# A change to a kernel

A Trainium2 kernel in raw Bass. Each change is traced through the code before it is run; then its result is given, and at the end why.

## The inputs

From the reference program:

~~~python
kernel_name = 'mk_macaron_d2_jaxref_r8_0cad33'
~~~

The reference program's inputs, by name, type and shape:

~~~text
L0_attn_x: float32 [4, 256, 512]
L0_attn_wq: float32 [512, 512]
L0_attn_wk: float32 [512, 128]
L0_attn_wv: float32 [512, 128]
L0_attn_wo: float32 [512, 512]
L0_ffn_gate_w: float32 [8, 512]
L0_ffn_base_w: float32 [512, 512]
L0_ffn_base_b: float32 [512]
L0_ffn_lora_A: float32 [8, 16, 512]
L0_ffn_lora_B: float32 [8, 512, 16]
L1_attn_in_proj_w: float32 [18560, 512]
L1_attn_conv_w: float32 [10240, 1, 4]
L1_attn_conv_b: float32 [10240]
L1_attn_dt_bias: float32 [128]
L1_attn_D: float32 [128]
L1_attn_norm_w: float32 [8192]
L1_attn_out_proj_w: float32 [512, 8192]
L1_ffn_W_gate: float32 [1376, 512]
L1_ffn_W_up: float32 [1376, 512]
L1_ffn_W_down: float32 [512, 1376]
~~~

## The kernel

This version passes the check below. Parts that the changes do not touch are left out, as marked.

~~~python
from contextlib import ExitStack
import numpy as np
import concourse.bass as bass
from concourse import mybir
ALU = mybir.AluOpType
ACT = mybir.ActivationFunctionType
F32 = mybir.dt.float32
F32R = mybir.dt.float32r
BF16 = mybir.dt.bfloat16
AX = mybir.AxisListType
P = 128
B, S, D = 4, 256, 512
KC = D // P
NT = B * S // P
# ... lines 15 to 18 left out
NH, NKV, HD = 32, 8, 16
NQKV = (NH + 2 * NKV) * HD
F = 1376
NF = -(-F // P)
MH, MP, NG, NST = 128, 64, 8, 128
INTER = MH * MP
TPG = INTER // NG // P
GROUP = INTER // NG
SLOTA, SLOTB = 6, 4
C_ID, C_MASK, C_NEG, C_A, C_IOTA, C_COS, C_SIN = 0, 128, 512, 640, 768, 776, 808
C_POW = 840
C_LOW = 848
C_END = 976
PX, PBC = 7, 5
CP_BC = NG * TPG * PX
CP_DT = CP_BC + NG * 2 * PBC
CP_END = CP_DT + 1
def build(nc, x_in, w0_in, b0_in, lb_in, wqkv_in, wo_in, fa_in, fb_in, ma_in, mb_in, dtw_in, chp_in, cst_in, out):
    ctx = ExitStack()
    top = [-(-nc.sbuf_base // 64) * 64]
    def place(name, shape, dt, at=None):
        size = int(np.prod(shape[1:])) * (2 if dt == BF16 else 4)
        where = top[0] if at is None else at
        t = nc.alloc_sbuf_tensor_at(name, shape, dt, offset=where)
        if at is None:
            top[0] += -(-size // 32) * 32
        assert where + size <= nc.sbuf_usable_end, name
        return t
    x = place("x", [P, NT, D], F32)
    xTh = place("xTh", [P, KC, NT * P], F32R)
    xTl = place("xTl", [P, KC, NT * P], F32R)
    cst = place("cst", [P, C_END], F32)
    chp = place("chp", [P, CP_END], F32)
    work = place("work", [P, 2, D], F32)
# ... lines 53 to 113 left out
    top[0] = region
# ... lines 115 to 118 left out
    top[0] = region
    dtt = place("dtt", [P, NT, MH], F32)
    ctok = place("ctok", [P, NT, MH], F32)
    wdt = place("wdt", [P, B, MH], F32)
    oacc_at = top[0]
    oacc = place("oacc", [P, NT, D], F32)
    csf = place("csf", [P, NT, P], F32, oacc_at)
    erow = place("erow", [P, B, P], F32, oacc_at + 4096)
    xc = place("xc", [P, 2, NT * P], F32)
    gt = place("gt", [P, 2, NT * P], F32)
    bT = place("bT", [P, NT * P], F32)
    cT = place("cT", [P, NT * P], F32)
    cbD = place("cbD", [P, NT, P], F32)
    cbO = place("cbO", [P, B, P], F32)
    xdt_at = top[0]
    xdt = place("xdt", [P, NT, P], F32)
    dA = place("dA", [P, NT, MH], F32, xdt_at)
# ... lines 136 to 142 stand in the diff
    sqt = place("sqt", [P, 512], F32)
    ss = place("ss", [P, NT], F32)
    rstd = place("rstd", [P, NT], F32)
    gpar = place("gpar", [P, 2, TPG * PX + 2 * PBC], F32)
    gc0 = place("gc0", [P, NT, 2 * TPG], F32)
    gc1 = place("gc1", [P, NT, 2], F32)
    ps = ctx.enter_context(nc.psum_tensor("ps", [P, 8, 512], F32))
    scr = nc.dram_tensor("scr_decays", (MH, NT + B, P), F32, kind="Internal").ap()
    ident = cst[:, C_ID:C_ID + P]
    tri = cst[:, C_MASK:C_MASK + P]
    ones = cst[:, C_MASK + P:C_MASK + P + 1]
    low = cst[:, C_LOW:C_LOW + P]
    def sem(name):
        return ctx.enter_context(nc.semaphore(name))
    x_in_s = [sem(f"x_loaded{t}") for t in range(NT)]
    cst_in_s = sem("constants_loaded")
    chp_s = sem("params_loaded")
# ... lines 160 to 165 left out
    x_new = sem("x_tile_updated")
    ln_var, ln_rstd, ln_norm, ln_tp, ln_hi, ln_lo = (
        sem(n) for n in ("ln_variance", "ln_rstd", "ln_normalized", "ln_transposed", "ln_hi", "ln_lo"))
# ... lines 169 to 173 left out
        sem(n) for n in ("a_projected", "a_v_ready", "a_rope_ready", "a_qk_transposed", "a_qT_ready", "a_kT_ready"))
    a_qh, a_ql, a_kh, a_kl, a_pt2 = (
        sem(n) for n in ("a_q_hi", "a_q_lo", "a_k_hi", "a_k_lo", "a_probsT_second_ready"))
    a_s, a_nm, a_exp, a_rc, a_p, a_tr, a_pt, a_pv, a_ohi, a_olo, a_o = (
        sem(n) for n in ("a_scores", "a_negmax", "a_exp", "a_recip", "a_probs", "a_probs_transposed", "a_probsT_ready",
                         "a_pv", "a_out_hi", "a_out_lo", "a_out_projected"))
    rawA_s = [sem(f"rawA_loaded{i}") for i in range(SLOTA)]
    rawB_s = [sem(f"rawB_loaded{i}") for i in range(SLOTB)]
    A_hi, A_lo, B_hi, B_lo = (sem(n) for n in ("wA_hi", "wA_lo", "wB_hi", "wB_lo"))
    f_gu, f_g, f_h, f_hh, f_hl = (
        sem(n) for n in ("f_gate_up", "f_silu", "f_hidden", "f_hidden_hi", "f_hidden_lo"))
    m_dtp, m_dts, m_dtd, m_dtt, m_dA, m_cst, m_csf, m_end, m_u, m_wdt, m_erow, m_ctt, m_ctok, m_scr = (
        sem(n) for n in ("m_dt_product", "m_dt_act", "m_dt_ready", "m_dt_transposed", "m_dA", "m_cumsum", "m_cs_ready",
                         "m_to_chunk_end", "m_chunk_end_decay", "m_end_weights", "m_start_decay", "m_cs_transposed",
                         "m_cs_tokens", "m_scratch_written"))
    m_dttok = sem("m_dt_tokens")
    m_in, m_acc, m_tap, m_conv, m_gate = (
        sem(n) for n in ("m_in_product", "m_conv_start", "m_conv_taps", "m_conv_silu", "m_gate_silu"))
    m_cb, m_cbm, m_exp, m_s, m_tr, m_xdt = (
        sem(n) for n in ("m_cb_product", "m_cb_masked", "m_exp", "m_s", "m_x_transposed", "m_xdt"))
    m_rows = [sem(f"m_rows_loaded{i}") for i in range(2)]
    m_y, m_yx, m_yg, m_yhi, m_ylo, m_sq, m_ss, m_out, m_osum = (
# ... lines 196 to 201 stand in the diff
    m_par = sem("m_params")
    out_s = sem("out_stored")
    XB = [0, 0, 8, 16, 24, 24 + NT * NG]
    A0M = 2 * 2 * NF
    A0G = A0M + 1
    NA_G = 2 + 2 * TPG
    A0F = A0G + NG * NA_G
    B0G = 2 * NF
    B0F = B0G + NG * TPG
    GCH = 2 * NA_G
    XCH = 4 + 2 * TPG
    OB = 2 * NF
    DN = [0, OB + NT * NG * TPG // 2]
    FREE = 2
    OBANK = (7, 3, 4)
    YBANK = (5, 6)
    TBANK = YBANK
    CBANK = (3, 4)
    AHEAD = 4
    def ln_tile(k, t):
        return (k, t) if t < NT else (k + 1, t - NT)
    def ln_steps(i, k):
        steps = {1 + j: (k, AHEAD + j) for j in range(NT - AHEAD)}
        if i == 0:
# ... lines 226 to 231 stand in the diff
        if v < TPG - 1:
            return g, [4 + 4 * (v + 1) + c for c in range(4)]
        return g + 1, [] if last else list(range(8))
    def step_tiles(v, last):
        if v < TPG - 2:
            return [2 + 2 * (v + 2), 3 + 2 * (v + 2)]
        if last:
            return []
        return [NA_G + i for i in (range(4) if v == TPG - 2 else (4, 5))]
# ... lines 241 to 243 left out
    def _(sp):
        xt = x_in.rearrange("b (c p) d -> p (b c) d", p=P)
        sp.dma_start(x[:, 0, :], xt[:, 0, :]).then_inc(x_in_s[0], 16)
        sp.dma_start(cst[:, :], cst_in).then_inc(cst_in_s, 16)
        for kc in range(KC):
            sp.dma_start(w0raw[:, kc, :], w0_in[:, kc, :]).then_inc(w0_s[kc], 16)
        for t in range(1, NT):
            sp.dma_start(x[:, t, :], xt[:, t, :]).then_inc(x_in_s[t], 16)
        sp.dma_start(lb_raw[:, :], lb_in).then_inc(lb_s, 16)
        sp.dma_start(bh[:, :], b0_in.partition_broadcast(P)).then_inc(b0_s, 16)
        sp.dma_start(chp[:, :], chp_in).then_inc(chp_s, 16)
        sp.dma_start(wqraw[:, :, :], wqkv_in).then_inc(wq_s, 16)
# ... lines 256 to 262 stand in the diff
            elif m >= 0:
                sp.wait_ge(f_gu, m + 1 if m < A0M else 4 * NF + m - A0F + 1)
            sp.dma_start(rawA[:, slot, :], src).then_inc(rawA_s[slot], 16)
        def load_B(n, src, g=0, per=0):
            slot, m = n % SLOTB, n - SLOTB
            if m >= B0F:
                sp.wait_ge(m_out, DN[1] + m - B0F + 1)
            elif m >= B0G or per:
                sp.wait_ge(m_out, g * (NT * per // 2) + OB + NT * ((m - B0G) // 2 + 1))
            elif m >= 0:
                sp.wait_ge(m_out, m + 1)
            sp.dma_start(rawB[:, slot, :], src).then_inc(rawB_s[slot], 16)
# ... lines 275 to 282 left out
        def mamba_A(i, g):
            src = ma_in[g * NA_G + i] if isinstance(g, int) else ma_in[bass.ds(g * NA_G + i, 1)].squeeze(0)
            load_A(A0G + i, src, g, NA_G)
        def mamba_B(i, g):
            src = mb_in[g * TPG + i] if isinstance(g, int) else mb_in[bass.ds(g * TPG + i, 1)].squeeze(0)
            load_B(B0G + i, src, g, TPG)
        def mamba_rows(v, g):
            k = g * TPG + v
            if not (isinstance(k, int) and k < 2):
                sp.wait_ge(m_y, 2 * (k - 1) + FREE)
            h = slice(2 * k, 2 * k + 2) if isinstance(k, int) else bass.ds(2 * k, 2)
            sp.dma_start(eb[:, v % 2, :, :, :], scr[h].partition_broadcast(P)).then_inc(m_rows[v % 2], 16)
        def step(v, g, last=False):
            for i in step_tiles(v, last):
                mamba_A(i, g)
            if not (last and v == TPG - 1):
                mamba_rows(*next_step(v, g))
            if v % 2 == 0 and not (last and v == TPG - 2):
                mamba_B(v + 2, g)
# ... lines 302 to 318 stand in the diff
            step(0, g + 1)
        for v in range(1, TPG):
            step(v, NG - 1, last=True)
        swiglu_loads(A0F, B0F, False)
        ot = out.rearrange("b (c p) d -> p (b c) d", p=P)
        for t in range(NT):
            sp.wait_ge(x_new, XB[5] + NT + t + 1)
            sp.dma_start(ot[:, t, :], x[:, t, :]).then_inc(out_s, 16)
        sp.wait_ge(out_s, 16 * NT)
    @block.gpsimd
    def _(pool):
# ... lines 330 to 401 left out
        def lo_A(n, g=0, per=0):
            pool.wait_ge(A_hi, g * per + n + 1)
            slot = n % SLOTA
            nc.gpsimd.tensor_tensor(wAl[:, slot, :], rawA[:, slot, :], wAh[:, slot, :].bitcast(F32),
                                    ALU.subtract).then_inc(A_lo, 1)
        def lo_B(n, g=0, per=0):
            pool.wait_ge(B_hi, g * per + n + 1)
            slot = n % SLOTB
# ... lines 410 to 414 left out
        def swiglu(i, k, a0, b0):
# ... lines 416 to 421 left out
            for s in range(2 * NF):
# ... lines 423 to 427 left out
                if s == NF and i == 0:
                    layer_rstd(k + 1, 0)
                    layer_rstd(k + 1, 1)
                if s in steps:
                    kn, t = steps[s]
# ... lines 433 to 442 stand in the diff
            pool.wait_ge(m_yg, 2 * (g * TPG + v) + p + 1 + FREE)
            half = slice(512 * p, 512 * p + 512)
            y = gt[:, v % 2, half]
            if v == 0:
                pool.wait_ge(m_ss, g + FREE)
                nc.gpsimd.tensor_tensor(sq[:, half], y, y, ALU.mult).then_inc(m_sq, 1)
            else:
                k = g * 2 * (TPG - 1) + 2 * (v - 1) + p + 1
                pool.wait_ge(m_sq, 2 * (g * TPG + v) + p + FREE)
                nc.gpsimd.tensor_tensor(sqt[:, :], y, y, ALU.mult).then_inc(m_sqt, 1)
                pool.wait_ge(m_sqt, k)
                nc.gpsimd.tensor_tensor(sq[:, half], sq[:, half], sqt[:, :], ALU.add).then_inc(m_sq, 1)
# ... lines 455 to 458 left out
        def step(v, g, last=False, first=False):
            for i in step_tiles(v, last):
                lo_A(A0G + i, g, NA_G)
            if v % 2 == 1 and not (last and v == TPG - 1):
                lo_B(B0G + v + 1, g, TPG)
                lo_B(B0G + v + 2, g, TPG)
            if last and v == TPG - 1:
                for u in range(4):
                    lo_A(A0F + u)
                lo_B(B0F)
            if v == 0 and not first:
                rstd_of(g - 1)
            square(v, g, 0)
            square(v, g, 1)
# ... lines 473 to 476 left out
        step(0, 0, first=True)
# ... lines 478 to 488 left out
    def _(act):
        def layer_hi(k, t, bank):
            act.wait_ge(ln_tp, 8 * k + t + 1)
            nc.scalar.activation(xTh[:, :, t * P:(t + 1) * P], ps[:, bank, :].rearrange("p (k t) -> p k t", k=KC),
                                 ACT.Copy).then_inc(ln_hi, 1)
        for kc in range(KC):
# ... lines 495 to 504 left out
        def hi_A(n, g=0, per=0):
            act.wait_ge(rawA_s[n % SLOTA], g * (16 * per // SLOTA) + after_slot_fill(n, SLOTA))
            nc.scalar.activation(wAh[:, n % SLOTA, :], rawA[:, n % SLOTA, :], ACT.Copy).then_inc(A_hi, 1)
        def hi_B(n, g=0, per=0):
            act.wait_ge(rawB_s[n % SLOTB], g * (16 * per // SLOTB) + after_slot_fill(n, SLOTB))
            nc.scalar.activation(wBh[:, n % SLOTB, :], rawB[:, n % SLOTB, :], ACT.Copy).then_inc(B_hi, 1)
# ... lines 511 to 600 left out
        def swiglu(i, k, a0, b0):
# ... lines 602 to 605 left out
            for s in range(2 * NF):
# ... lines 607 to 613 left out
                if n >= 2:
                    act.wait_ge(f_h, n - 1)
                nc.scalar.activation(gs[:, n % 2, :], ps[:, 2 * (n % 2), :], ACT.Silu).then_inc(f_g, 1)
                if s in steps:
                    layer_hi(*steps[s], 2 - 2 * (n % 2))
                act.wait_ge(f_h, n + 1)
                if s >= 2:
# ... lines 621 to 643 stand in the diff
            else:
                px = chp[:, bass.ds(g * (TPG * PX), TPG * PX)]
                pbc = chp[:, bass.ds(g * (2 * PBC) + CP_BC, 2 * PBC)]
            nc.scalar.activation(gpar[:, slot, 0:TPG * PX], px, ACT.Copy).then_inc(m_par, 1)
            nc.scalar.activation(gpar[:, slot, TPG * PX:], pbc, ACT.Copy).then_inc(m_par, 1)
        def fetch_starts(to, g, n):
            heads = slice(2 * TPG * g, 2 * TPG * g + n) if isinstance(g, int) else bass.ds(g * (2 * TPG), n)
            nc.scalar.activation(to[:, :, :], ctok[:, :, heads], ACT.Copy).then_inc(m_par, 1)
# ... lines 652 to 670 stand in the diff
                dst = (bT, cT)[tile][:, half]
                if not (isinstance(g, int) and g == 0):
                    act.wait_ge(m_cb, g * B)
            else:
                v = (tile - 2) // 2
# ... lines 676 to 696 stand in the diff
        def decay_exp(v, g, p):
            act.wait_ge(m_neg, 2 * (g * TPG + v) + p + 1)
            e = eb[:, v % 2, :, 4 * p:4 * p + 4, :].rearrange("p h t q -> p h (t q)")
            nc.scalar.activation(e, e, ACT.Exp, scale=-1.0).then_inc(m_exp, 1)
        def y_hi(g, v, p):
            k = g * TPG + v
            act.wait_ge(m_yg, 2 * k + p + 1 + FREE)
            act.wait_ge(m_out, g * (NT * TPG // 2) + OB + NT * (v // 2) - 4 + 4 * p)
            half = slice(512 * p, 512 * p + 512)
            nc.scalar.activation(yTh[:, v % 2, half], gt[:, v % 2, half], ACT.Copy,
                                 scale=param(0, 2 + 2 * v, 6)).then_inc(m_yhi, 1)
        def step(v, g, last=False, first=False):
# ... lines 709 to 711 left out
            slot = 0
# ... lines 713 to 760 left out
                y_hi(g, v, 1)
            gate_silu(gn, gate[1])
            decay_exp(*vn, 0)
            decay_exp(*vn, 1)
# ... lines 765 to 811 stand in the diff
        for g in range(NG - 1):
            for v in range(2, TPG):
                step(v, g)
            step(0, g + 1)
            step(1, g + 1)
# ... lines 817 to 820 left out
    def _(dve):
        count = [0]
        def link(ins):
            count[0] += 1
            ins.then_inc(dve_step, 1)
            dve.wait_ge(dve_step, count[0])
        def layer_stats(k, t):
            s = t % 2
            if k == 0:
                dve.wait_ge(x_in_s[t], 16)
            else:
                dve.wait_ge(x_new, XB[k] + t + 1)
            link(nc.vector.bn_stats(bst[:, s, :], x[:, t, :]))
            link(nc.vector.bn_aggr(bmv[:, s, :], bst[:, s, :]))
            nc.vector.tensor_scalar(brs[:, s:s + 1], bmv[:, s, 1:2], EPS, None, ALU.add).then_inc(ln_var, 1)
        def layer_norm(k, t):
            s = t % 2
            dve.wait_ge(ln_rstd, 8 * k + t + 1)
            if 8 * k + t >= 2:
                dve.wait_ge(ln_tp, 8 * k + t - 1)
            nc.vector.tensor_scalar(work[:, s, :], x[:, t, :], bmv[:, s, 0:1], brs[:, s:s + 1],
                                    ALU.subtract, ALU.mult).then_inc(ln_norm, 1)
        def layer_lo(k, t, bank):
            dve.wait_ge(ln_hi, 8 * k + t + 1)
            cols = slice(t * P, (t + 1) * P)
            nc.vector.tensor_tensor(xTl[:, :, cols], ps[:, bank, :].rearrange("p (k t) -> p k t", k=KC),
                                    xTh[:, :, cols].bitcast(F32), ALU.subtract).then_inc(ln_lo, 1)
        def layer(k, first, end, bank, update=None):
            for t in range(first, end + 2):
                if update and t < NT:
                    update(t)
                if t < NT:
                    layer_stats(k, t)
                if first <= t - 1 < NT:
                    layer_norm(k, t - 1)
                if t - 2 >= first:
                    layer_lo(k, t - 2, bank + t % 2)
# ... lines 858 to 999 left out
        def swiglu(i, k):
# ... lines 1001 to 1009 left out
            for s in range(2 * NF):
# ... lines 1011 to 1015 left out
                nc.vector.tensor_tensor(hs[:, n % 2, :], ps[:, 2 * (n % 2) + 1, :], gs[:, n % 2, :],
                                        ALU.mult).then_inc(f_h, 1)
# ... lines 1018 to 1022 left out
                if s in steps:
                    kn, t = steps[s]
                    if t % 4 < 3:
                        layer_norm(kn, t + 1)
                    if t % 4 < 2:
                        layer_stats(kn, t + 2)
                if s == NF and i == 0:
# ... lines 1030 to 1047 stand in the diff
                per = 2 * PBC
            else:
                at = (tile - 2) // 2 * PX + which
                per = TPG * PX
            if isinstance(g, int):
# ... lines 1053 to 1065 stand in the diff
                else:
                    dve.wait_ge(m_tap, 3 * n + j - 1)
                nc.vector.scalar_tensor_tensor(out=acc[:, :, j:S], in0=src[:, :, 0:S - j],
                                               scalar=param(g, c // 2, 3 - j), in1=acc[:, :, j:S],
                                               op0=ALU.mult, op1=ALU.add).then_inc(m_tap, 1)
        def mask_cb(g, b):
            bank = CBANK[b % 2]
            dve.wait_ge(m_cb, B * g + b + 1)
            same = ps[:, bank, :].rearrange("p (s q) -> p s q", s=2)[:, :, 0:P]
            nc.vector.tensor_tensor(cbD[:, 2 * b:2 * b + 2, :], same, tri.unsqueeze(1).to_broadcast([P, 2, P]), ALU.mult)
            nc.vector.tensor_copy(cbO[:, b, :], ps[:, bank, P:2 * P]).then_inc(m_cbm, 1)
        def scale_x(v, g, p):
# ... lines 1078 to 1080 left out
            src = ps[:, TBANK[p], :].rearrange("p (t h d) -> p t h d", t=4, h=2)
            nc.vector.tensor_tensor(xdt[:, 4 * p:4 * p + 4, :].rearrange("p t (h d) -> p t h d", h=2), src,
                                    dtt[:, 4 * p:4 * p + 4, h].unsqueeze(3).to_broadcast([P, 4, 2, MP]), ALU.mult)
            nc.vector.tensor_tensor(xo[:, 2 * p:2 * p + 2, :].rearrange("p t (h d) -> p t h d", h=2), src[:, 0:4:2],
                                    wdt[:, 2 * p:2 * p + 2, h].unsqueeze(3).to_broadcast([P, 2, 2, MP]),
# ... lines 1086 to 1092 stand in the diff
            w = cbO[:, 2 * p:2 * p + 2, :].rearrange("p t q -> p (t q)")
            nc.vector.tensor_tensor(e, e, w.unsqueeze(1).to_broadcast([P, 2, 2 * P]), ALU.mult)
        def decay(v, g, p):
            dve.wait_ge(m_exp, 2 * (g * TPG + v) + p + 1)
            e = eb[:, v % 2, :, 4 * p:4 * p + 4, :].rearrange("p h t q -> p h (t q)")
            w = cbD[:, 4 * p:4 * p + 4, :].rearrange("p t q -> p (t q)")
            nc.vector.tensor_tensor(e, e, w.unsqueeze(1).to_broadcast([P, 2, 4 * P]), ALU.mult).then_inc(m_s, 1)
        def skip(g, v, p):
            k = 2 * (g * TPG + v) + p
            half = slice(512 * p, 512 * p + 512)
            dve.wait_ge(m_y, k + 1 + FREE)
            nc.vector.scalar_tensor_tensor(out=xc[:, v % 2, half], in0=xc[:, v % 2, half],
                                           scalar=param(g, 2 + 2 * v, 5), in1=ps[:, YBANK[p], :], op0=ALU.mult,
                                           op1=ALU.add).then_inc(m_yx, 1)
        def gate(g, v, p):
            k = 2 * (g * TPG + v) + p
            half = slice(512 * p, 512 * p + 512)
# ... lines 1110 to 1113 left out
        def y_lo(g, v, p):
            half = slice(512 * p, 512 * p + 512)
# ... lines 1116 to 1142 left out
        def step(v, g, last=False, first=False):
# ... lines 1144 to 1180 left out
            if v % 2 == 1:
                for t in range(4 if more else NT):
                    evacuate(v, g, t)
            if more:
                decay(*vn, 0)
# ... lines 1186 to 1213 stand in the diff
        step(2, 0)
        for g in range(NG - 1):
            for v in range(3, TPG):
                step(v, g)
            for v in range(3):
# ... lines 1219 to 1223 left out
    def _(pe):
        def mm(o, l, r, start, end, **kw):
            return nc.tensor.matmul(o, l, r, start=start, stop=end, **kw)
        def product(o, lh, ll, rh, rl, start=True, end=True, **kw):
            passes = [(a, b) for l, r in ((lh, rh), (lh, rl), (ll, rh)) for a, b in zip(l, r)]
            for n, (a, b) in enumerate(passes):
                last = mm(o, a, b, start and n == 0, end and n == len(passes) - 1, **kw)
            return last
        def layer_transpose(k, t, bank, single):
            pe.wait_ge(ln_norm, 8 * k + t + 1)
            need = 8 * k + t + (0 if single else -1)
            if need >= 1:
                pe.wait_ge(ln_lo, need)
            for kc in range(KC):
                last = nc.tensor.transpose(ps[:, bank, kc * P:(kc + 1) * P], work[:, t % 2, kc * P:(kc + 1) * P], ident)
            last.then_inc(ln_tp, 1)
# ... lines 1240 to 1379 left out
        def wA(n):
            s = n % SLOTA
            v = [w[:, s, :].rearrange("p (k c) -> p k c", k=KC) for w in (wAh, wAl)]
            return [v[0][:, kc, :] for kc in range(KC)], [v[1][:, kc, :] for kc in range(KC)]
        def swiglu(i, k, a0, b0):
# ... lines 1385 to 1389 left out
            for s in range(2 * NF + 1):
                n = 2 * NF * i + s
                if s < 2 * NF:
                    half = s // NF
                    if s % NF == 0:
                        pe.wait_ge(ln_lo, 8 * k + 4 + 4 * half)
                    if s - 1 in steps:
                        kn, t = steps[s - 1]
                        pe.wait_ge(ln_lo, 8 * kn + t + 1)
                    if n >= 2:
                        pe.wait_ge(f_h, n - 1)
                    for u in range(2):
                        na = a0 + 2 * s + u
                        pe.wait_ge(A_lo, na + 1)
                        wh, wl = wA(na)
                        cols = slice(512 * half, 512 * half + 512)
                        last = product(ps[:, 2 * (n % 2) + u, :], wh, wl, [xTh[:, kc, cols] for kc in range(KC)],
                                       [xTl[:, kc, cols] for kc in range(KC)])
                        last.then_inc(f_gu, 1)
# ... lines 1409 to 1414 stand in the diff
                    if m % NF == 0 and (m > 0):
                        pe.wait_ge(x_new, XB[k] + 8 + 4)
                    pe.wait_ge(f_hl, n)
                    pe.wait_ge(B_lo, nb + 1)
                    slot = (n - 1) % 2
                    for q in range(4):
                        cols = slice(q * P, (q + 1) * P)
                        last = product(ps[:, 4 + q, :], [hh[:, slot, cols]], [hl[:, slot, cols]],
# ... lines 1423 to 1435 stand in the diff
                ptile = p // 2
                if ptile < 2 or ptile % 2 == 0:
# ... lines 1438 to 1447 stand in the diff
        def bc(g, b):
            bank = CBANK[b % 2]
# ... lines 1450 to 1456 stand in the diff
            mm(ps[:, bank, 0:256], bT[:, o:o + P], cT[:, o:o + S], True, True)
            mm(ps[:, bank, 256:384], bT[:, o + P:o + S], cT[:, o + P:o + S], True, True).then_inc(m_cb, 1)
        def transposes(v, g, p):
            k = g * TPG + v
            pe.wait_ge(m_conv, g * XCH + 4 + 2 * v + p + 1)
            if not (isinstance(k, int) and k == 0):
                pe.wait_ge(m_yx, 2 * k + p - 1 + FREE)
            for t in range(4):
                cols = slice((4 * p + t) * P, (4 * p + t + 1) * P)
# ... lines 1466 to 1486 left out
        def out_products(v, g, half, end=False):
# ... lines 1488 to 1514 left out
        def step(v, g, last=False, first=False):
# ... lines 1516 to 1520 left out
            if v % 2 == 0 and not first:
                vp, gp = (v - 1, g) if v else (TPG - 1, g - 1)
# ... lines 1523 to 1536 left out
                transposes(*next_step(v, g), 0)
                transposes(*next_step(v, g), 1)
            if v % 2 == 1:
                out_products(v, g, 0, not more)
# ... lines 1541 to 1590 stand in the diff
        for g in range(NG - 1):
            for v in range(1, TPG):
                step(v, g)
            step(0, g + 1)
# ... lines 1595 to 1615 left out
        rows = slice(k * P, (k + 1) * P)
# ... lines 1617 to 1659 left out
    chp = _np.concatenate([px.transpose(1, 0, 2).reshape(P, -1), pbc.transpose(2, 0, 1, 3).reshape(P, -1),
                           a["L1_attn_dt_bias"].reshape(P, 1)], 1)
# ... lines 1662 to 1674 left out
~~~

## The check

Each version is built for the chip and then run in the instruction-level simulator with its race detector on. The run must end, and the outputs must be finite and agree with the reference within bounds. A version can fail by a data race, a semaphore race, a deadlock, NaN or inf, wrong values, a read of memory that it has not written, or a refusal by the build. The simulator fills memory that was never written with NaN and refuses most reads of bytes that still belong to an earlier tile.

## Change 1, to the kernel above

~~~diff
--- before.py
+++ after.py
@@ -136,7 +136,8 @@
     xo = place("xo", [P, B, P], F32)
     eb_at = top[0]
     eb = place("eb", [P, 2, 2, NT + B, P], F32)
-    dts = place("dts", [P, 3, NT * P], F32, eb_at)
+    yT_at = top[0]
+    dts = place("dts", [P, 3, NT * P], F32, yT_at)
     yTh = place("yTh", [P, 2, NT * P], F32R)
     yTl = place("yTl", [P, 2, NT * P], F32R)
     sq = place("sq", [P, NT * P], F32)
@@ -196,6 +197,7 @@
         sem(n) for n in ("m_y", "m_y_skip", "m_y_gated", "m_y_hi", "m_y_lo", "m_sq", "m_sumsq", "m_out_product",
                          "m_out_summed"))
     m_sqt = sem("m_square")
+    m_first = [sem(f"m_first_rows_loaded{i}") for i in range(2)]
     m_neg = sem("m_decay_exponent")
     m_rstd = sem("m_rstd")
     m_var = sem("m_mean_square")
@@ -226,6 +228,26 @@
             steps.update({NF + 2 + j: (k + 1, j) for j in range(AHEAD)})
         return steps
     block = ctx.enter_context(nc.Block())
+    FIRST = [0, 2, 4, 6, 1, 3, 5, 7]
+    FIRST_CONV = [0, 2, 4, 1, 3, 5]
+    FIRST_BANK = {0: 0, 2: 2, 4: 1, 6: 3, 1: 0, 3: 2, 5: 1, 7: 0}
+    def chunk_bank(g, c):
+        return FIRST_BANK[c] if g == 0 and c < 8 else c % 3
+    def chunk_count(g, c):
+        return FIRST.index(c) + 1 if g == 0 and c < 8 else g * GCH + c + 1
+    def conv_index(g, c):
+        if g == 0 and c < 8:
+            return FIRST_CONV.index(c)
+        return g * XCH + (c if c < 4 else 4 + (c // 2 - 2) // 2 * 2 + c % 2)
+    def conv_acc(g, c):
+        n = conv_index(g, c)
+        if n == 0 or n == 1:
+            return sq[:, 512 * n:512 * n + 512]
+        if n == 2:
+            return sqt[:, :]
+        if n == 3 or n == 4:
+            return gt[:, 1, 512 * (n - 3):512 * (n - 3) + 512]
+        return work[:, n % 2, :]
     def next_step(v, g):
         return (v + 1, g) if v < TPG - 1 else (0, g + 1)
     def step_chunks(v, g, last):
@@ -256,7 +278,9 @@
         sp.dma_start(worh[:, :, :], wo_in).then_inc(wo_s, 16)
         def load_A(n, src, g=0, per=0):
             slot, m = n % SLOTA, n - SLOTA
-            if A0G <= m and n < A0F + SLOTA:
+            if A0G <= m < A0G + 4:
+                sp.wait_ge(m_in, chunk_count(0, 2 * (m - A0G) + 1))
+            elif A0G <= m and n < A0F + SLOTA:
                 sp.wait_ge(m_in, g * (2 * per) + 2 * (m - A0G) + 2)
             elif m == A0M:
                 sp.wait_ge(m_dtp, 2)
@@ -302,17 +326,30 @@
                 mamba_B(v + 3, g)
         swiglu_loads(0, 0, True)
         load_A(A0M, dtw_in)
-        for i in range(6):
+        for i in range(5):
             mamba_A(i, 0)
         mamba_B(0, 0)
         mamba_B(1, 0)
-        sp.wait_ge(m_csf, 2)
-        sp.dma_start(scr[:, 0:NT, :], csf[:, :, :]).then_inc(m_scr, 16)
+        def first_rows(p):
+            rows, last = slice(4 * p, 4 * p + 4), slice(4 * p + 1, 4 * p + 4, 2)
+            sp.wait_ge(m_csf, p + 1)
+            sp.dma_start(scr[:, rows, :], csf[:, rows, :]).then_inc(m_scr, 16)
+            sp.wait_ge(m_scr, 16 * (p + 1))
+            sp.dma_start(eb[:, 0, :, rows, :], scr[0:2, rows, :].partition_broadcast(P)).then_inc(m_first[p], 16)
+            for h in range(2):
+                sp.dma_start(eb[:, 0, h, NT + 2 * p:NT + 2 * p + 2, :],
+                             scr[h, last, :].partition_broadcast(P)).then_inc(m_first[p], 16)
+        first_rows(0)
+        mamba_A(5, 0)
+        for i in step_tiles(0, False):
+            mamba_A(i, 0)
+        first_rows(1)
+        mamba_B(2, 0)
+        mamba_B(3, 0)
         sp.wait_ge(m_erow, 1)
         sp.dma_start(scr[:, NT:NT + B, :], erow[:, :, :]).then_inc(m_scr, 16)
-        sp.wait_ge(m_scr, 32)
-        mamba_rows(0, 0)
-        step(0, 0)
+        sp.wait_ge(m_scr, 48)
+        mamba_rows(1, 0)
         for g in range(NG - 1):
             for v in range(1, TPG):
                 step(v, g)
@@ -433,10 +470,10 @@
                     if t % 4 < 2:
                         layer_rstd(kn, t + 2)
         swiglu(0, 3, 0, 0)
+        lo_A(A0M + 4)
+        lo_A(A0M + 5)
         for t in range(AHEAD, NT):
             layer_rstd(4, t)
-        for n in range(4, 6):
-            lo_A(A0M + n)
         lo_B(B0G)
         lo_B(B0G + 1)
         def square(v, g, p):
@@ -621,23 +658,8 @@
                     act.wait_ge(m_out, DN[i] + s - 1)
                 nc.scalar.activation(hh[:, n % 2, :], hs[:, n % 2, :], ACT.Copy).then_inc(f_hh, 1)
         act.wait_ge(l0_lora, 2 * NT)
+        act.wait_ge(chp_s, 16)
         swiglu(0, 3, 0, 0)
-        for t in range(AHEAD, NT):
-            layer_hi(4, t, 3 + t % 2)
-            if t < AHEAD + 2:
-                hi_A(A0M + t)
-        hi_B(B0G)
-        hi_B(B0G + 1)
-        act.wait_ge(m_dtp, 2)
-        act.wait_ge(chp_s, 16)
-        flat = ps[:, 6:8, :].rearrange("p a n -> p (a n)")
-        nc.scalar.activation(dts[:, 0, :], flat, ACT.Identity, bias=chp[:, CP_DT:CP_DT + 1]).then_inc(m_dts, 1)
-        act.wait_ge(m_dts, 1)
-        nc.scalar.activation(dts[:, 1, :], dts[:, 0, :], ACT.Abs).then_inc(m_dts, 1)
-        act.wait_ge(m_dts, 2)
-        nc.scalar.activation(dts[:, 2, :], dts[:, 1, :], ACT.Exp, scale=-1.0).then_inc(m_dts, 1)
-        act.wait_ge(m_dts, 3)
-        nc.scalar.activation(dts[:, 1, :], dts[:, 2, :], ACT.Ln, bias=1.0).then_inc(m_dts, 1)
         def fetch_params(slot, g):
             if isinstance(g, int):
                 px, pbc = chp[:, g * TPG * PX:(g + 1) * TPG * PX], chp[:, CP_BC + g * 2 * PBC:CP_BC + (g + 1) * 2 * PBC]
@@ -652,19 +674,17 @@
         def param(slot, tile, which):
             at = TPG * PX + tile * PBC + which if tile < 2 else (tile - 2) // 2 * PX + which
             return gpar[:, slot, at:at + 1]
-        def conv_index(g, c):
-            tile = c // 2
-            return g * XCH + (c if tile < 2 else 4 + (tile - 2) // 2 * 2 + c % 2)
         def conv_start(g, c, slot):
             n = conv_index(g, c)
-            k = conv_index(0, c)
-            act.wait_ge(m_in, g * GCH + c + 1)
-            if not (isinstance(g, int) and g == 0 and k < 2):
+            act.wait_ge(m_in, chunk_count(g, c))
+            if n >= 6:
                 act.wait_ge(m_conv, n - 1)
-            nc.scalar.activation(work[:, k % 2, :], ps[:, c % 3, :], ACT.Identity, bias=param(slot, c // 2, 4),
+            elif n == 5:
+                act.wait_ge(ln_tp, 40)
+            nc.scalar.activation(conv_acc(g, c), ps[:, chunk_bank(g, c), :], ACT.Identity,
+                                 bias=param(slot, c // 2, 4),
                                  scale=param(slot, c // 2, 3)).then_inc(m_acc, 1)
         def conv_silu(g, c):
-            k = conv_index(0, c)
             tile, half = c // 2, slice(512 * (c % 2), 512 * (c % 2) + 512)
             act.wait_ge(m_tap, 3 * conv_index(g, c) + 3)
             if tile < 2:
@@ -676,21 +696,24 @@
                 dst = xc[:, v % 2, half]
                 if not (isinstance(g, int) and g * TPG + v < 2):
                     act.wait_ge(m_yg, 2 * (g * TPG + v - 1) + FREE)
-            nc.scalar.activation(dst, work[:, k % 2, :], ACT.Silu).then_inc(m_conv, 1)
+            nc.scalar.activation(dst, conv_acc(g, c), ACT.Silu).then_inc(m_conv, 1)
         def gate_silu(g, c):
             v = (c // 2 - 2) // 2
-            act.wait_ge(m_in, g * GCH + c + 1)
+            act.wait_ge(m_in, chunk_count(g, c))
             if not (isinstance(g, int) and g * TPG + v < 2):
                 act.wait_ge(m_ylo, 2 * (g * TPG + v - 1) + FREE)
                 act.wait_ge(m_sq, 2 * (g * TPG + v - 1) + FREE)
-            nc.scalar.activation(gt[:, v % 2, 512 * (c % 2):512 * (c % 2) + 512], ps[:, c % 3, :],
+            nc.scalar.activation(gt[:, v % 2, 512 * (c % 2):512 * (c % 2) + 512], ps[:, chunk_bank(g, c), :],
                                  ACT.Silu).then_inc(m_gate, 1)
         def spans(v, g, p):
             k = g * TPG + v
-            act.wait_ge(m_rows[v % 2], 16 * (g * (TPG // 2) + v // 2 + 1))
+            if k == 0:
+                act.wait_ge(m_first[p], 48)
+            else:
+                act.wait_ge(m_rows[v % 2], 16 * (k // 2 + v % 2))
             for h in range(2):
                 for t in range(4 * p, 4 * p + 4):
-                    start = gc1[:, t, h:h + 1] if v == 0 else gc0[:, t, 2 * v + h:2 * v + h + 1]
+                    start = ctok[:, t, h:h + 1] if k == 0 else gc1[:, t, h:h + 1] if v == 0 else gc0[:, t, 2 * v + h:2 * v + h + 1]
                     last = nc.scalar.activation(eb[:, v % 2, h, t, :], eb[:, v % 2, h, t, :], ACT.Relu, bias=start,
                                                 scale=-1.0)
             last.then_inc(m_neg, 1)
@@ -765,47 +788,88 @@
             if v % 2 == 1:
                 hi_B(B0G + v + 1, g, TPG)
                 hi_B(B0G + v + 2, g, TPG)
+        def dt_act(p, i):
+            cols = slice(512 * p, 512 * p + 512)
+            if i == 0:
+                act.wait_ge(m_dtp, p + 1)
+                nc.scalar.activation(dts[:, 0, cols], ps[:, (3, 6)[p], :], ACT.Identity,
+                                     bias=chp[:, CP_DT:CP_DT + 1]).then_inc(m_dts, 1)
+                return
+            act.wait_ge(m_dts, 4 * p + i)
+            if i == 1:
+                nc.scalar.activation(dts[:, 1, cols], dts[:, 0, cols], ACT.Abs).then_inc(m_dts, 1)
+            elif i == 2:
+                nc.scalar.activation(dts[:, 2, cols], dts[:, 1, cols], ACT.Exp, scale=-1.0).then_inc(m_dts, 1)
+            else:
+                nc.scalar.activation(dts[:, 1, cols], dts[:, 2, cols], ACT.Ln, bias=1.0).then_inc(m_dts, 1)
+        def dt_tokens(p):
+            act.wait_ge(m_dtt, p + 1)
+            nc.scalar.activation(dtt[:, 4 * p:4 * p + 4, :], ps[:, (7, 6)[p], :].rearrange("p (t h) -> p t h", t=4),
+                                 ACT.Copy).then_inc(m_dttok, 1)
+        def running_sums(p):
+            act.wait_ge(m_cst, p + 1)
+            nc.scalar.activation(csf[:, 4 * p:4 * p + 4, :], ps[:, 4, :].rearrange("p (t l) -> p t l", t=4),
+                                 ACT.Copy).then_inc(m_csf, 1)
+        def token_sums(p):
+            act.wait_ge(m_ctt, p + 1)
+            nc.scalar.activation(ctok[:, 4 * p:4 * p + 4, :], ps[:, 7, :].rearrange("p (t h) -> p t h", t=4),
+                                 ACT.Copy).then_inc(m_ctok, 1)
+        def end_decay(p):
+            act.wait_ge(m_end, p + 1)
+            nc.scalar.activation(wdt[:, 2 * p:2 * p + 2, :],
+                                 ps[:, YBANK[p], 0:2 * P].rearrange("p (b h) -> p b h", b=2), ACT.Exp).then_inc(m_u, 1)
+        def first_exp(p):
+            e = eb[:, 0, :, NT + 2 * p:NT + 2 * p + 2, :].rearrange("p h t q -> p h (t q)")
+            nc.scalar.activation(e, e, ACT.Exp)
+            decay_exp(0, 0, p)
         fetch_params(1, 0)
         act.wait_ge(m_par, 2)
         conv_start(0, 0, 1)
+        hi_A(A0M + 4)
+        hi_A(A0M + 5)
+        layer_hi(4, 4, 4)
+        dt_act(0, 0)
+        dt_act(0, 1)
+        layer_hi(4, 5, 5)
+        dt_act(0, 2)
+        conv_start(0, 2, 1)
+        layer_hi(4, 6, 4)
+        layer_hi(4, 7, 5)
+        dt_act(0, 3)
+        conv_start(0, 4, 1)
+        hi_B(B0G)
+        hi_B(B0G + 1)
+        dt_tokens(0)
+        dt_act(1, 0)
+        dt_act(1, 1)
+        dt_act(1, 2)
+        running_sums(0)
+        dt_act(1, 3)
         conv_start(0, 1, 1)
-        for a in range(2):
-            act.wait_ge(m_dtt, a + 1)
-            nc.scalar.activation(dtt[:, 4 * a:4 * a + 4, :], ps[:, 6 + a, :].rearrange("p (t h) -> p t h", t=4),
-                                 ACT.Copy).then_inc(m_dttok, 1)
+        conv_start(0, 3, 1)
+        dt_tokens(1)
+        token_sums(0)
         conv_silu(0, 0)
+        conv_silu(0, 2)
+        conv_start(0, 5, 1)
+        running_sums(1)
+        conv_silu(0, 4)
         conv_silu(0, 1)
-        conv_start(0, 2, 1)
-        conv_start(0, 3, 1)
-        for a in range(2):
-            act.wait_ge(m_cst, a + 1)
-            nc.scalar.activation(csf[:, 4 * a:4 * a + 4, :], ps[:, 4 + a, :].rearrange("p (t l) -> p t l", t=4),
-                                 ACT.Copy).then_inc(m_csf, 1)
+        conv_silu(0, 3)
+        gate_silu(0, 6)
+        token_sums(1)
+        spans(0, 0, 0)
+        conv_silu(0, 5)
+        gate_silu(0, 7)
+        hi_A(A0G + 5)
+        end_decay(0)
+        end_decay(1)
+        first_exp(0)
+        spans(0, 0, 1)
+        first_exp(1)
         act.wait_ge(m_csf, 2)
         nc.scalar.activation(erow[:, :, :], csf[:, 1:NT:2, :], ACT.Exp).then_inc(m_erow, 1)
-        act.wait_ge(m_end, 1)
-        nc.scalar.activation(wdt[:, :, :], ps[:, 3, :].rearrange("p (b h) -> p b h", b=B), ACT.Exp).then_inc(m_u, 1)
-        for a in range(2):
-            act.wait_ge(m_ctt, a + 1)
-            nc.scalar.activation(ctok[:, 4 * a:4 * a + 4, :], ps[:, 6 + a, :].rearrange("p (t h) -> p t h", t=4),
-                                 ACT.Copy).then_inc(m_ctok, 1)
-        act.wait_ge(m_ctok, 2)
-        fetch_starts(gc1, 0, 2)
-        act.sem_inc(m_par, 3)
-        act.wait_ge(m_par, 6)
-        spans(0, 0, 0)
-        spans(0, 0, 1)
-        decay_exp(0, 0, 0)
-        decay_exp(0, 0, 1)
-        conv_silu(0, 2)
-        conv_silu(0, 3)
-        hi_A(A0G + 5)
-        conv_start(0, 4, 1)
-        conv_start(0, 5, 1)
-        conv_silu(0, 4)
-        conv_silu(0, 5)
-        gate_silu(0, 6)
-        gate_silu(0, 7)
+        act.sem_inc(m_par, 4)
         act.sem_inc(m_yhi, FREE)
         step(0, 0, first=True)
         step(1, 0, first=True)
@@ -1030,18 +1094,12 @@
                     layer_stats(k + 1, 0)
                     layer_norm(k + 1, 0)
                     layer_stats(k + 1, 1)
-                if s % NF == NF - 1:
+                if s % NF == NF - 1 and (i, s) != (0, 2 * NF - 1):
                     dve.wait_ge(m_out, DN[i] + s + 1)
                     for q in range(4):
                         t = 4 * (s // NF) + q
                         nc.vector.scalar_tensor_tensor(out=x[:, t, :], in0=ps[:, 4 + q, :], scalar=0.5, in1=x[:, t, :],
                                                        op0=ALU.mult, op1=ALU.add).then_inc(x_new, 1)
-        swiglu(0, 3)
-        layer(4, AHEAD, NT, 3)
-        dve.wait_ge(m_dts, 4)
-        link(nc.vector.scalar_tensor_tensor(out=dts[:, 0, :], in0=dts[:, 0, :], scalar=0.0, in1=dts[:, 1, :],
-                                            op0=ALU.max, op1=ALU.add))
-        nc.vector.tensor_scalar(dts[:, 0, :], dts[:, 0, :], 0.001, 100.0, ALU.max, ALU.min).then_inc(m_dtd, 1)
         def param(g, tile, which):
             if tile < 2:
                 at = CP_BC + tile * PBC + which
@@ -1053,13 +1111,10 @@
                 at = at + g * per
                 return chp[:, at:at + 1]
             return chp[:, bass.ds(g * per + at, 1)]
-        def conv_index(g, c):
-            tile = c // 2
-            return g * XCH + (c if tile < 2 else 4 + (tile - 2) // 2 * 2 + c % 2)
         def taps(g, c, which=(1, 2, 3)):
-            n, k = conv_index(g, c), conv_index(0, c)
-            acc = work[:, k % 2, :].rearrange("p (b l) -> p b l", b=2)
-            src = ps[:, c % 3, :].rearrange("p (b l) -> p b l", b=2)
+            n = conv_index(g, c)
+            acc = conv_acc(g, c).rearrange("p (b l) -> p b l", b=2)
+            src = ps[:, chunk_bank(g, c), :].rearrange("p (b l) -> p b l", b=2)
             for j in which:
                 if j == 1:
                     dve.wait_ge(m_acc, n + 1)
@@ -1086,7 +1141,11 @@
                                     ALU.mult).then_inc(m_xdt, 1)
         def decay_off(v, g, p):
             k = g * TPG + v
-            dve.wait_ge(m_rows[v % 2], 16 * (g * (TPG // 2) + v // 2 + 1))
+            if k == 0:
+                dve.wait_ge(m_first[p], 48)
+                dve.wait_ge(m_exp, p + 1)
+            else:
+                dve.wait_ge(m_rows[v % 2], 16 * (k // 2 + v % 2))
             if v == 0:
                 dve.wait_ge(m_cbm, B * (g + 1))
             e = eb[:, v % 2, :, NT + 2 * p:NT + 2 * p + 2, :].rearrange("p h t q -> p h (t q)")
@@ -1186,28 +1245,68 @@
                 decay(*vn, 1)
             else:
                 mean_square(g, 5)
+        def add_down(t):
+            nc.vector.scalar_tensor_tensor(out=x[:, t, :], in0=ps[:, t, :], scalar=0.5, in1=x[:, t, :],
+                                           op0=ALU.mult, op1=ALU.add).then_inc(x_new, 1)
+        def dt_clip(p):
+            cols = slice(512 * p, 512 * p + 512)
+            dve.wait_ge(m_dts, 4 * p + 4)
+            link(nc.vector.scalar_tensor_tensor(out=dts[:, 0, cols], in0=dts[:, 0, cols], scalar=0.0,
+                                                in1=dts[:, 1, cols], op0=ALU.max, op1=ALU.add))
+            nc.vector.tensor_scalar(dts[:, 0, cols], dts[:, 0, cols], 0.001, 100.0, ALU.max,
+                                    ALU.min).then_inc(m_dtd, 1)
+        def decay_rate(p):
+            dve.wait_ge(m_dttok, p + 1)
+            rows = slice(4 * p, 4 * p + 4)
+            nc.vector.tensor_tensor(dA[:, rows, :], dtt[:, rows, :],
+                                    cst[:, C_A:C_A + MH].unsqueeze(1).to_broadcast([P, 4, MH]),
+                                    ALU.mult).then_inc(m_dA, 1)
+        def end_weights(p):
+            dve.wait_ge(m_u, p + 1)
+            nc.vector.tensor_tensor(wdt[:, 2 * p:2 * p + 2, :], wdt[:, 2 * p:2 * p + 2, :],
+                                    dtt[:, 4 * p:4 * p + 4:2, :], ALU.mult).then_inc(m_wdt, 1)
+        swiglu(0, 3)
         taps(0, 0)
+        dve.wait_ge(m_out, DN[0] + 2 * NF)
+        add_down(4)
+        layer_stats(4, 4)
+        add_down(5)
+        layer_stats(4, 5)
+        layer_norm(4, 4)
+        add_down(6)
+        layer_norm(4, 5)
+        layer_stats(4, 6)
+        layer_lo(4, 4, 4)
+        add_down(7)
+        layer_norm(4, 6)
+        layer_stats(4, 7)
+        layer_lo(4, 5, 5)
+        layer_norm(4, 7)
+        layer_lo(4, 6, 4)
+        layer_lo(4, 7, 5)
+        dt_clip(0)
+        taps(0, 2)
+        decay_rate(0)
+        taps(0, 4)
+        dt_clip(1)
         taps(0, 1)
-        dve.wait_ge(m_dttok, 2)
-        nc.vector.tensor_tensor(dA[:, :, :], dtt[:, :, :],
-                                cst[:, C_A:C_A + MH].unsqueeze(1).to_broadcast([P, NT, MH]),
-                                ALU.mult).then_inc(m_dA, 1)
-        dve.wait_ge(m_u, 1)
-        nc.vector.tensor_tensor(wdt[:, :, :], wdt[:, :, :], dtt[:, 0:NT:2, :], ALU.mult).then_inc(m_wdt, 1)
-        for c in range(2, 6):
-            taps(0, c)
+        decay_rate(1)
+        taps(0, 3)
+        taps(0, 5)
         for b in range(B):
             mask_cb(0, b)
         dve.sem_inc(m_yg, FREE)
         dve.sem_inc(m_ylo, FREE)
         dve.sem_inc(m_yx, FREE)
         dve.sem_inc(m_osum, FREE)
-        decay_off(0, 0, 0)
-        decay_off(0, 0, 1)
-        dve.wait_ge(m_wdt, 1)
+        end_weights(0)
+        end_weights(1)
+        dve.wait_ge(m_wdt, 2)
         scale_x(0, 0, 0)
         scale_x(0, 0, 1)
+        decay_off(0, 0, 0)
         decay(0, 0, 0)
+        decay_off(0, 0, 1)
         decay(0, 0, 1)
         step(0, 0, first=True)
         step(1, 0)
@@ -1409,6 +1508,8 @@
                 if s in steps:
                     pe.wait_ge(f_g, n)
                     layer_transpose(*steps[s], 2 - 2 * (n % 2), True)
+                if s == 2 * NF and i == 0:
+                    chunk(0, 0)
                 if s >= 1:
                     m = s - 1
                     nb = b0 + m
@@ -1423,13 +1524,22 @@
                                        [wBh[:, nb % SLOTB, :]], [wBl[:, nb % SLOTB, :]],
                                        m % NF == 0, m % NF == NF - 1)
                     last.then_inc(m_out, 1)
-        swiglu(0, 3, 0, 0)
         def in_chunk(g, c):
             tile, half = c // 2, c % 2
             n = A0G + tile
-            if half == 0:
-                pe.wait_ge(A_lo, g * NA_G + n + 1)
-            if not (isinstance(g, int) and g == 0 and c < 3):
+            pe.wait_ge(A_lo, g * NA_G + n + 1)
+            if g == 0 and c < 8:
+                bank = chunk_bank(g, c)
+                if c == 0:
+                    pe.wait_ge(f_h, 2 * NF - 1)
+                elif c == 2:
+                    pe.wait_ge(f_g, 2 * NF)
+                elif c == 6:
+                    pe.wait_ge(m_dts, 1)
+                elif c % 2:
+                    pe.wait_ge(ln_lo, 40)
+                    pe.wait_ge(m_tap, 3 * {1: 0, 3: 1, 5: 2, 7: 3}[c] + 3)
+            else:
                 p = c - 3
                 gp = g if p >= 0 else g - 1
                 p = p % GCH
@@ -1438,10 +1548,10 @@
                     k = p if ptile < 2 else 4 + (ptile - 2) // 2 * 2 + p % 2
                     pe.wait_ge(m_tap, 3 * (gp * XCH + k) + 3)
                 else:
-                    pe.wait_ge(m_gate, gp * 2 * TPG + (ptile - 3) // 2 * 2 + p % 2 + 1)
+                    pe.wait_ge(m_gate, gp * 2 * TPG + (ptile - 3) // 2 * 2 + p % 2 + 1 + (g == 0 and c == 9))
             wh, wl = wA(n)
             cols = slice(512 * half, 512 * half + 512)
-            return product(ps[:, c % 3, :], wh, wl, [xTh[:, kc, cols] for kc in range(KC)],
+            return product(ps[:, chunk_bank(g, c), :], wh, wl, [xTh[:, kc, cols] for kc in range(KC)],
                            [xTl[:, kc, cols] for kc in range(KC)])
         def chunk(g, c):
             in_chunk(g, c).then_inc(m_in, 1)
@@ -1450,7 +1560,7 @@
             if b >= 2:
                 pe.wait_ge(m_cbm, B * g + b - 1)
             else:
-                pe.wait_ge(m_conv, XCH * g + 4)
+                pe.wait_ge(m_conv, XCH * g + (4 if g else 5))
                 if not (isinstance(g, int) and g == 0):
                     pe.wait_ge(m_osum, 32 * g - 8 + FREE)
             o = b * S
@@ -1541,50 +1651,67 @@
             if not more:
                 out_products(v, g, 1)
                 sum_squares(g, 5)
-        pe.wait_ge(A_lo, A0M + 1)
-        pe.wait_ge(ln_lo, 8 * 4 + AHEAD)
-        chunk(0, 0)
+        def dt_product(p):
+            wh, wl = wA(A0M)
+            cols = slice(512 * p, 512 * p + 512)
+            product(ps[:, (3, 6)[p], :], wh, wl, [xTh[:, kc, cols] for kc in range(KC)],
+                    [xTl[:, kc, cols] for kc in range(KC)]).then_inc(m_dtp, 1)
+        def dt_transpose(p):
+            pe.wait_ge(m_dtd, p + 1)
+            for t in range(4):
+                cols = slice((4 * p + t) * P, (4 * p + t + 1) * P)
+                last = nc.tensor.transpose(ps[:, (7, 6)[p], t * P:(t + 1) * P], dts[:, 0, cols], ident)
+            last.then_inc(m_dtt, 1)
+        def sums(p):
+            pe.wait_ge(m_dA, p + 1)
+            if p:
+                pe.wait_ge(m_csf, 1)
+            for t in range(4):
+                last = mm(ps[:, 4, t * P:(t + 1) * P], dA[:, 4 * p + t, :], tri, True, True)
+            last.then_inc(m_cst, 1)
+            if p:
+                pe.wait_ge(m_dttok, 2)
+            mm(ps[:, YBANK[p], 0:2 * P].rearrange("p (b h) -> p b h", b=2), low, dA[:, 4 * p:4 * p + 4:2, :],
+               True, True).then_inc(m_end, 1)
+        def sums_transpose(p):
+            pe.wait_ge(m_csf, p + 1)
+            if p:
+                pe.wait_ge(m_ctok, 1)
+            else:
+                pe.wait_ge(m_dttok, 1)
+            for t in range(4):
+                last = nc.tensor.transpose(ps[:, 7, t * P:(t + 1) * P], csf[:, 4 * p + t, :], ident)
+            last.then_inc(m_ctt, 1)
+        swiglu(0, 3, 0, 0)
+        pe.wait_ge(f_h, 2 * NF)
+        dt_product(0)
+        chunk(0, 2)
+        layer_transpose(4, 4, 4, False)
+        chunk(0, 4)
+        layer_transpose(4, 5, 5, False)
+        chunk(0, 6)
+        layer_transpose(4, 6, 4, False)
+        layer_transpose(4, 7, 5, False)
         pe.wait_ge(x_new, XB[4] + NT)
-        wh, wl = wA(A0M)
-        for half in range(2):
-            if half:
-                for t in range(AHEAD, NT):
-                    layer_transpose(4, t, 3 + t % 2, False)
-                pe.wait_ge(ln_lo, 40)
-            cols = slice(512 * half, 512 * half + 512)
-            last = product(ps[:, 6 + half, :], wh, wl, [xTh[:, kc, cols] for kc in range(KC)],
-                           [xTl[:, kc, cols] for kc in range(KC)])
-            last.then_inc(m_dtp, 1)
-        for c in range(1, 3):
-            chunk(0, c)
-        pe.wait_ge(m_dtd, 1)
-        for a in range(2):
-            for t in range(4):
-                cols = slice((4 * a + t) * P, (4 * a + t + 1) * P)
-                last = nc.tensor.transpose(ps[:, 6 + a, t * P:(t + 1) * P], dts[:, 0, cols], ident)
-            last.then_inc(m_dtt, 1)
+        pe.wait_ge(ln_lo, 40)
+        dt_product(1)
+        dt_transpose(0)
+        chunk(0, 1)
+        sums(0)
         chunk(0, 3)
-        pe.wait_ge(m_dA, 1)
-        for a in range(2):
-            for t in range(4):
-                last = mm(ps[:, 4 + a, t * P:(t + 1) * P], dA[:, 4 * a + t, :], tri, True, True)
-            last.then_inc(m_cst, 1)
-        mm(ps[:, 3, :].rearrange("p (b h) -> p b h", b=B), low, dA[:, 0:NT:2, :], True, True).then_inc(m_end, 1)
-        chunk(0, 4)
-        for a in range(2):
-            pe.wait_ge(m_csf, a + 1)
-            pe.wait_ge(m_dttok, a + 1)
-            for t in range(4):
-                last = nc.tensor.transpose(ps[:, 6 + a, t * P:(t + 1) * P], csf[:, 4 * a + t, :], ident)
-            last.then_inc(m_ctt, 1)
-        for c in range(5, 8):
-            chunk(0, c)
-        pe.wait_ge(m_ctok, 2)
-        pe.wait_ge(m_u, 1)
+        sums_transpose(0)
+        pe.wait_ge(m_dts, 5)
+        dt_transpose(1)
+        chunk(0, 5)
+        sums(1)
+        chunk(0, 7)
+        sums_transpose(1)
+        pe.wait_ge(m_gate, 1)
         for b in range(B):
             bc(0, b)
         pe.sem_inc(m_y, FREE)
         pe.sem_inc(m_ss, FREE)
+        pe.wait_ge(m_u, 2)
         transposes(0, 0, 0)
         transposes(0, 0, 1)
         step(0, 0, first=True)
~~~

### Trace

1. Hunks in order.
 - `dts` moves from `eb_at` to `yT_at`.
 - `m_first` is added.
 - `FIRST`, `chunk_bank`, `chunk_count`, `conv_index` and `conv_acc` set a new order, PSUM banks and accumulators (`sq`, `sqt`, `gt[:, 1]`, `work`).
 - `load_A` gets a new first branch.
 - The SP prologue gets `first_rows`.
 - Pool moves `lo_A(A0M + 4)` and `lo_A(A0M + 5)`.
 - ACT splits its dt and sums work by half, and changes the waits in `conv_start`, `gate_silu` and `spans`.
 - DVE changes `taps`, `decay_off`, `add_down` and the halves.
 - PE puts `chunk(0, 0)` inside swiglu, changes the waits in `in_chunk` and `bc`, and gets a new prologue.

2. Space and aliasing. `dts` is 3*1024*4 = 12288 bytes at `yT_at`, over `yTh` (8192) and the first 4096 bytes of `yTl`. `place` with `at` does not move `top`. `yTh` is first written by `y_hi`, which waits on `m_yg`. That lies behind `y`, after `dt_transpose(1)` in PE order. The alias closes.

3. Constants: NF = 11, A0M = 44, A0G = 45, TPG = 8, NA_G = 18, GCH = 36, XCH = 20. The PE order of chunks is 0, 2, 4, 6, 1, 3, 5, 7, equal to `FIRST`. The conv order on ACT and DVE is 0, 2, 4, 1, 3, 5, equal to `FIRST_CONV`, so the `m_acc`, `m_tap` and `m_conv` counts agree. `bc` waits for 5 convs, which takes in chunks 0 to 3. `transposes(0,0,1)` waits for 6, which takes in chunk 5.

4. Is each first bank free?
 - Chunk 0, bank 0: `f_h` 21 covers n = 20.
 - Chunk 2, bank 2: `f_g` 22.
 - dt half 0, bank 3: `f_h` 22. Chunk 4, bank 1, comes after it.
 - Chunk 6, bank 3: `m_dts` 1, after the dt read.
 - Chunks 1, 3, 5, 7: `m_tap` 3, 6, 9, 12, the taps of chunks 0, 2, 4, 1 in banks 0, 2, 1, 0.
 - Chunk 9, bank 0, needs gate 7: the wait is `m_gate` 1 + 1 = 2.
 - `bc` in bank 3 waits for `m_gate` 1, and bank 4 is behind `m_csf` 2.
 All of these are ordered.

5. Does `chunk(0, 0)` see its xT columns? At s = 17 PE waits for `ln_lo` 36, which is layer 4 tile 3. Its weight tile needs `A_lo` 46. The hi and lo of tiles 44 to 47 lie in left-out swiglu lines, consistent with the old code picking up at `A0M + 4`. No fault appears there.

6. Accumulators. Conv index 5 uses `work[:, 1]`, last read by the transpose of tile 7, and `ln_tp` 40 covers it. Index 6 waits for `m_conv` 5, with `ln_tp` 40 already waited. Indices 3 and 4 lie in `gt[:, 1]`, and the gate of v = 1 comes after index 6's wait for `m_conv` 5 on ACT, which covers their silu.

7. `spans(0, 0, p)` reads `ctok` without `m_ctok`. For p = 0, `token_sums(1)` waits for `m_ctt` 2, and PE raised that only after `m_ctok` 1. For p = 1, `decay_exp(0,0,0)` waits for `m_neg` 1, raised by a later ACT instruction, and the Trainium skill calls ScalarE's queue strict FIFO. This is the weaker chain, but it holds.

8. Row semaphores. `m_first[p]` gets three DMAs, 48, waited in full. `m_scr` goes 16, 32, 48. For k = 1 `m_rows[1]` is waited at 16; for k = 2 `m_rows[0]` at 16; for k = 3 at 32. `m_par` is 2 + 4 = 6, as the old 2 + 1 + 3.

9. Prologue cycle? SP's `mamba_A(5, 0)` has m = 44 and needs `m_dtp` 2, after `first_rows(0)`, which needs `m_csf` 1. PE's `sums(0)` follows `dt_product(1)`, and neither needs tile 5. Chunk 6 waits for `dt_act(0,0)`, which needs `m_dtp` 1 and stands behind `layer_hi(4,4)`; `dt_product(0)` and that transpose are issued earlier. No cycle is visible.

10. `load_A`: `if A0G <= m < A0G + 4: sp.wait_ge(m_in, chunk_count(0, 2 * (m - A0G) + 1))`. For g = 0, i = 6..9, m = 45..48, and the values are 5, 6, 7, 8: right. But `mamba_A` passes `load_A(A0G + i, src, g, NA_G)`, so n and m carry no group offset; only `g` does. Is the branch also taken for g >= 1? `step(0, g)` loads i = 6, 7 and `step(1, g)` loads i = 8, 9 in every group, so m is again 45..48. The wait is then 5..8 where the removed path gave g*36 + 2, 4, 6, 8. For g = 1, i = 6 that is 5 instead of 38.

11. Does something else order it? That load writes `rawA` slot (45+6)%6 = 3. Its previous tenant is tile 0 of group 1, loaded by `step(6, 0)` as i = 18, n = 63, slot 3. Its readers are ACT's `hi_A` and Pool's `lo_A`, whose `A_lo` is consumed by group 1 chunk 0. `step_chunks(7)` gives PE those chunks in step 7. SP in `step(7, 0)` waits for `m_in` 34 and 36 for i = 22, 23 (group 0 chunks only), then `mamba_rows(0, 1)` waits for `m_y` 2*7 + 2 = 16, the y products through k = 6. `transposes` of the next k waits for the skip of the previous one, so y of 6 belongs to step 6, before group 1 chunk 0.

12. Can Pool's reader be implied by `m_y` 16 or `m_in` 36? Chunk 35 needs tile 17's `A_lo`, not tile 18's. Pool's `lo_A` of i = 18 stands in its step 6 before `square(6, ...)`. ACT's gate for v = 7 needs only squares through k = 5, which precede that `lo_A`. SP odd steps load no B by the printed branch, and `m_out` waits rest on y halves from ACT and DVE. Some PE and ACT step bodies are left out, but no printed wait carries the Pool read to SP. The DMA write of `rawA[:, 3, :]` is therefore unordered with the read of group 1's tile 0. It recurs in each group from 1 to 7.

13. The prologue counts, banks and aliases hold. The weakened wait in `load_A` leaves a DMA write against `rawA` readers, which a race detector should meet on entering group 1. If timing let the DMA run early, wrong values could follow, but the race comes first. The forecast is a data race.

Verdict before the run: it fails with a data race (chance of passing: 10 in 100).

### Result

The version failed with a data race.

~~~text
RaceCondition: Single-core race (core 0)
WRITE(rawA_62) without proper synchronization with prior op READ(wAl_59) which is PE instruction #3523, but this WRITE is only synchronized with PE instructions through #3506. The current op is SDMA packets on HWDGE queue of SP (qSPDynamicHW) engines 0,1,2,3,4,5,6,7,8,9,10,11,12,13,14,15 (#136 on engine 0).
Prior Instruction I-18015 :  PE Matmult out=[dt.float32@ps_set:[[4096, 128], [1, 512]]] in=[dt.float32r@xTh_50_set:[[4096, 128], [1, 512]], dt.float32r@wAl_59_set+1536:[[3072, 128], [1, 128]]] start_tensor_calc=False stop_tensor_calc=False tile_size=(128, 128) tile_position=(0, 0) 
Current Instruction I-380 :  SP DMACopy wait:S[m_in_product]>=5 out=[dt.float32@rawA_62_set+1536:[[3072, 128], [1, 512]]] in=[dt.float32@ma_in_set+1572864:[[512, 128], [1, 512]]] queue=qSPDynamicHW mode=Copy oob_is_err=True cce_op=AluOpType.bypass single_packet=False ant_dge_precooked=True  update:S[rawA_loaded3]+=16
~~~

## Trying a fix

Step 10 found it. `ma_in_set+1572864` is tile 24 of 65536 elements, so g = 1, i = 6; slot 3 is `rawA_62_set+1536`, guarded by `m_in_product` >= 5 instead of 38. The named reader is a PE matmul on `wAl_59`, likely sharing `rawA`'s bytes. The new branch must apply to group 0 only.

~~~diff
--- before.py
+++ after.py
@@ -279,5 +279,5 @@
         def load_A(n, src, g=0, per=0):
             slot, m = n % SLOTA, n - SLOTA
-            if A0G <= m < A0G + 4:
+            if g == 0 and A0G <= m < A0G + 4:
                 sp.wait_ge(m_in, chunk_count(0, 2 * (m - A0G) + 1))
             elif A0G <= m and n < A0F + SLOTA:
~~~

Groups 1 to 7 fall through to the old wait, g * 36 + 2, 4, 6, 8 for i = 6 to 9, which covers both chunks of the replaced tile; group 0 keeps 5 to 8. The other new helpers, `chunk_bank`, `chunk_count` and `conv_index`, already test the group. No count, space or order changes. The remaining risk is a fault in later groups that the race hid, and the unchanged recurrence there makes that small. Chance of passing: 90 in 100.

The patched version passed the check.

The run confirms that the group test removes the race in the simulator; the patched version was not run on a chip. The patch cures the fault: loads of groups 1 to 7 wait again for both chunks of the tile they replace. It gives up no part of the change, since group 0 keeps its new counts. The placement of `wAl` is left out, but the message pairs a read of `wAl` at +1536 with the write of `rawA` at +1536, so the two share those bytes.

## Why change 1 failed

A load into a slot must wait until both chunks of the old tile have finished. This rule is the code's own slot reuse. Before the change, the general count in `load_A` carried `g * (2 * per)` and so moved with the group.

On a chip. The harm is possible there too: DMA engines do not wait on semaphores, the issuing sequencer does, so new weights can land under a running product (not run).

The trace in hindsight. The forecast was right, and step 10 decided it.

Step 11 is incomplete: "Its readers are ACT's `hi_A` and Pool's `lo_A`". The message also has PE reading those bytes as `wAl`, and that is the pair reported. Step 12 thus argues about the Pool read, which the message does not name. It also rests on left-out step bodies, so that pair stays open. Step 11's point that SP's waits do not reach group 1 chunk 0 is borne out: the write is ordered only after PE work that precedes the read.

Step 5 leans on left-out swiglu lines. The patched version keeps everything that steps 2 to 9 cleared, and its pass agrees with those steps in the simulator.

To carry over. When a prologue-only wait count is added to a helper that loops call with group-free indices, check that its condition also tests the group, and compare the count with the general formula for the first later group.
